# A change to a kernel

A Trainium2 kernel in Tile for eight cores. Each change is traced through the code before it is run; then its result is given, and at the end why.

## The inputs

From the reference program:

~~~python
kernel_name = 'mk_cond_seq_d2_seqx_r4_2e5cb8'
~~~

The reference program's inputs, by name, type and shape, before any split over the cores:

~~~text
x: bfloat16 [2, 1024, 256]
cond_2048: bfloat16 [2, 512]
mask_BxS_ff1: bfloat16 [2, 1024]
mask_BxSx1_fk1: bfloat16 [2, 1024, 1]
L0_cond_norm_w: bfloat16 [256]
L0_cond_norm_b: bfloat16 [256]
L0_cond_q_w: bfloat16 [256, 256]
L0_cond_q_b: bfloat16 [256]
L0_cond_k_w: bfloat16 [256, 256]
L0_cond_k_b: bfloat16 [256]
L0_cond_v_w: bfloat16 [256, 256]
L0_cond_v_b: bfloat16 [256]
L0_cond_emb_w: bfloat16 [512, 512]
L0_cond_emb_b: bfloat16 [512]
L0_cond_sb_norm_w: bfloat16 [256]
L0_cond_sb_norm_b: bfloat16 [256]
L0_cond_out_w: bfloat16 [256, 256]
L0_cond_out_b: bfloat16 [256]
L1_cond_ln_w: bfloat16 [256]
L1_cond_ln_b: bfloat16 [256]
L1_cond_Wq: bfloat16 [256, 256]
L1_cond_bq: bfloat16 [256]
L1_cond_Wk: bfloat16 [256, 256]
L1_cond_bk: bfloat16 [256]
L1_cond_Wv: bfloat16 [256, 256]
L1_cond_bv: bfloat16 [256]
L1_cond_W_emb: bfloat16 [512, 512]
L1_cond_b_emb: bfloat16 [512]
L1_cond_ln2_w: bfloat16 [256]
L1_cond_ln2_b: bfloat16 [256]
L1_cond_W_out: bfloat16 [256, 256]
L1_cond_b_out: bfloat16 [256]
~~~

## The kernel

This version passes the check below. Parts that the changes do not touch are left out, as marked.

~~~python
import math
from contextlib import ExitStack
import ml_dtypes
import numpy as np
from concourse import bass, mybir
from concourse.masks import make_identity
from concourse.kernels.custom_comms.operand import DstId, remote_transfer
from concourse.libnrt import PhysicalAddress, get_dma_mask_from_physical, logical_to_physical_core_id
AF = mybir.ActivationFunctionType
OP = mybir.AluOpType
AX = mybir.AxisListType
ET = mybir.EngineType
F32 = mybir.dt.float32
I32 = mybir.dt.int32
BF = mybir.dt.bfloat16
EPS = 1e-5
SHIFT = 24.0
GROUPS = [list(range(8))]
def input_shard_spec():
    return {
        "x": ("core_a", ("core_b", "hbm"), None),
        "cond_2048": ("core_a", None),
        "mask_BxS_ff1": ("core_a", None),
        "mask_BxSx1_fk1": ("core_a", None, None),
    }
def chip_of(arm):
    rank = arm.logical % 8
    phys = lambda r: logical_to_physical_core_id(arm.logical - rank + r, arm.node_id_4, trn_type="TRN2")
    assert phys(rank) == int(arm) % 128 and all(phys(r) // 8 == phys(rank) // 8 for r in range(8))
    return rank, phys(rank), phys
def run(*gens):
    res = [None] * len(gens)
    live = list(range(len(gens)))
    while live:
        for i in list(live):
            try:
                next(gens[i])
            except StopIteration as e:
                res[i] = e.value
                live.remove(i)
    return res
def stagger(first, second, extras, warm):
    order = [(0, 1), (1, 1), (0, 3), (1, 1), (3, 1), (0, 1), (1, 1), (0, 1), (1, 1), (0, 1), (2, 1), (1, 2), (0, 1), (2, 1), (1, 2)]
    gens = [first, second]
    for i, n in order:
        for _ in range(n):
            extras.pop(0)() if i == 2 else warm() if i == 3 else next(gens[i])
    return run(first, second)
def kernel(tc, ins, outs):
# ... lines 50 to 63 left out
    ):
        def bank(name, dt=F32):
            return psm.tile([128, 512] if dt == F32 else [128, 1024], dt, name=name, tag="m")
        def abank(name, dt=F32):
            return psa.tile([128, 512] if dt == F32 else [128, 1024], dt, name=name, tag="acc")
        def sbank(name, dt=F32):
            return pss.tile([128, 1024] if dt == F32 else [128, 2048], dt, name=name, tag="s")
        wq = wp.tile([128, 2, 256], BF, name="wq")
        wk = wp.tile([128, 2, 256], BF, name="wk")
        wv = wp.tile([128, 2, 256], BF, name="wv")
        ct = wp.tile([128, 8], BF, name="ct")
        pcv = lambda w: w.rearrange("(c p) n -> p c n", p=128)
        par, ind = ct[:, 0:4], ct[:, 4:8]
        identity = wp.tile([128, 128], BF, name="identity")
        make_identity(nc, identity[:])
        ident = identity[:]
        xq = wp.tile([128, 2, 256], BF, name="xq")
        nc.sync.dma_start(out=xq[:], in_=x[0].rearrange("(t p) d -> p t d", p=128))
        nc.scalar.dma_start(out=wk[:], in_=pcv(ins["L0_cond_k_w"][:, :]))
        rows1 = wp.tile([4, 128], BF, name="rows1")
        rowsq = wp.tile([2, 128], BF, name="rowsq")
# ... lines 85 to 89 left out
        rowsm = wp.tile([8, 128], BF, name="rowsm")
        nc.sync.dma_start(out=rowsm[:], in_=ins["mask_BxS_ff1"][0].rearrange("(r p) -> r p", p=128))
        kq = [wp.tile([128, 2, 2, 128], BF, name=f"kq{i}") for i in range(4)]
        vq = [wp.tile([128, 2, 16, 17], BF, name=f"vq{i}") for i in range(4)]
        kvx = ExitStack()
        cckv = kvx.enter_context(tc.collective(replica_groups=GROUPS, shared_outs=[t_[:] for t_ in kq[1:] + vq[1:]], sems=6, alternate_barrier_sems=True))
        def send_quarter(qs, sems):
            for arm in tc.SwitchCoreId([ET.Pool], n=256):
                rank, src, phys = chip_of(arm)
                taken, transfers = 0, []
                for i in range(1, 4):
                    r = (rank & 4) + ((rank - i) & 3)
                    free = get_dma_mask_from_physical(src, phys(r)) & ~taken
                    mask = sum(1 << e for e in [e for e in range(16) if free >> e & 1][:4])
                    taken |= mask
                    to = PhysicalAddress.from_phys(phys(r))
                    transfers.append(remote_transfer(dst_ids=[DstId(rid=to.rid, pnc=to.pnc)], dma_engine_mask=mask, remote_sem=sems[i - 1].sem, src=qs[0][:], dst=qs[i][:]))
                cckv.remote_dma_fused(transfers)
        pid_sp = nc.sync.partition_id()
        nc.sync.dma_start(out=wv[:], in_=pcv(ins["L0_cond_v_w"][:, :]))
        def brow(name):
            t = wp.tile([128, 256], BF, name="b_" + name)
            nc.sync.dma_start(out=t[:], in_=ins[name][:].partition_broadcast(128))
            return t
        vb = brow("L0_cond_v_b")
        rows2 = wp.tile([26, 128], BF, name="rows2")
        r = 0
        rix = {}
        for k, ap_ in [("cond", ins["cond_2048"][0])] + [(k, ins[k][:]) for k in [
                "L0_cond_emb_b", "L0_cond_sb_norm_w", "L0_cond_sb_norm_b",
                "L1_cond_ln_w", "L1_cond_ln_b", "L1_cond_bq", "L1_cond_b_emb", "L1_cond_ln2_w", "L1_cond_ln2_b"]]:
            n = ap_.shape[0] // 128
            nc.sync.dma_start(out=rows2[r:r + n, :], in_=ap_.rearrange("(c p) -> c p", p=128))
            rix[k] = r
            r += n
        m1row = wp.tile([2, 128], BF, name="m1row")
        nc.sync.dma_start(out=m1row[:], in_=ins["mask_BxSx1_fk1"][0, bass.ds((pid_sp & 3) * 256, 256), 0].rearrange("(t p) -> t p", p=128))
        def wload(name, nk):
            t = wp.tile([128, nk, ins[name].shape[1]], BF, name="w_" + name)
            nc.sync.dma_start(out=t[:], in_=pcv(ins[name][:, :]))
            return t
        wo0 = wload("L0_cond_out_w", 2)
        we0 = wload("L0_cond_emb_w", 4)
        ob0 = brow("L0_cond_out_b")
        wk1 = wload("L1_cond_Wk", 2)
        wv1 = wload("L1_cond_Wv", 2)
        we1 = wload("L1_cond_W_emb", 4)
        wq1 = wload("L1_cond_Wq", 2)
        bv1 = brow("L1_cond_bv")
        wo1 = wload("L1_cond_W_out", 2)
        bo1 = brow("L1_cond_b_out")
        zt = wp.tile([128, 512], BF, name="zt")
        nc.vector.memset(zt[:], 0.0)
        pid_v = nc.vector.partition_id()
        act0 = wp.tile([1, 1], F32, name="act0")
        nc.vector.memset(act0[:], 0.0)
        nc.scalar.activation(act0[:], act0[:], AF.Exp)
        v1 = wp.tile([128, 2, 8, 33], BF, name="v1")
        nc.gpsimd.memset(v1[:, :, :, 32:33], 1.0)
        mhalf = wp.tile([128, 2], F32, name="mhalf")
        nc.gpsimd.memset(mhalf[:], -0.5)
        ebase = wp.tile([128, 2], F32, name="ebase")
        nc.gpsimd.memset(ebase[:], math.e)
        def g_rstd(src, name, centre=None):
            s6 = ap.tile([128, 6], F32, name="s6_" + name, tag="s6", bufs=4)
            mv = ap.tile([128, 2], F32, name="mv_" + name, tag="mv", bufs=8)
            ve = ap.tile([128, 1], F32, name="ve_" + name, tag="ve", bufs=4)
            rs = ap.tile([128, 1], F32, name="rs_" + name, tag="rs", bufs=8)
            nc.vector.bn_stats(s6[:], src)
            yield
            nc.vector.bn_aggr(mv[:], s6[:])
            yield
            nc.vector.tensor_scalar(ve[:], mv[:, 1:2], EPS, None, OP.add)
            nc.gpsimd.tensor_tensor(rs[:], ve[:], mhalf[:, 0:1], OP.pow)
            if centre is not None:
                nc.vector.tensor_scalar(centre, src, mv[:, 0:1], None, OP.subtract)
            yield
            return mv[:, 0:1], rs[:]
        def g_diag(src, name):
            xc = ap.tile([128, 256], BF, name="xc_" + name, tag="xc", bufs=4)
            dg = ap.tile([128, 128], BF, name="dg_" + name, tag="dg", bufs=4)
            _, rs = yield from g_rstd(src, name, xc[:])
            nc.vector.tensor_scalar(dg[:], ident, rs, None, OP.mult)
            yield
            return xc, dg
        def g_norm(src, name):
            mean, rs = yield from g_rstd(src, name)
            xh = ap.tile([128, 256], BF, name="xh_" + name, tag="xh", bufs=6)
            nc.vector.tensor_scalar(xh[:], src, mean, rs, OP.subtract, OP.mult)
            yield
            return xh
        def warm(n, name, cols=512):
            w = sbank("warm" + name)
            for _ in range(n):
                nc.tensor.matmul(w[:, 0:cols], lhsT=zt[:, 0:128], rhs=zt[:, 0:cols], start=True, stop=True)
# ... lines 185 to 187 left out
        qp = wp.tile([128, 2, 2, 4, 128], BF, name="qp")
        parb = par.unsqueeze(2).to_broadcast([128, 4, 128])
        warm(7, "0")
        c1 = wp.tile([128, 4], F32, name="c1")
        c1q = wp.tile([128, 2], F32, name="c1q")
        pt = bank("pt_r1", BF)
        nc.tensor.transpose(pt[:, 0:4], rows1[:], ident[0:4, 0:4])
        warm(2, "1", 256)
        mcol = wp.tile([128, 2], F32, name="mcol")
        kw = wp.tile([128, 2], F32, name="kw")
        vbm = wp.tile([128, 2, 256], BF, name="vbm")
        xTo = [[wp.tile([128, 128], BF, name=f"xTo{t}{c}") for c in range(2)] for t in range(2)]
        def v_evac(m, pv):
            nc.vector.scalar_tensor_tensor(vq[0][:, m, :, 0:16], pv.rearrange("p (h d) -> p h d", h=16), mcol[:, m:m + 1], vbm[:, m, :].rearrange("p (h d) -> p h d", h=16), OP.mult, OP.add)
        def own_tp(t, xh, alloc, act):
            tp = [alloc(f"tpo{t}{c}", BF) for c in range(2)]
            for c in range(2):
                nc.tensor.transpose(tp[c][:, 0:128], xh[:, c * 128:c * 128 + 128], ident)
            if act:
                nc.scalar.activation(xTo[t][0][:], tp[0][:, 0:128], AF.Identity, bias=nb(0), scale=nw(0))
            else:
                nc.vector.tensor_scalar(xTo[t][0][:], tp[0][:, 0:128], nw(0), nb(0), OP.mult, OP.add)
            nc.scalar.activation(xTo[t][1][:], tp[1][:, 0:128], AF.Identity, bias=nb(1), scale=nw(1))
        def own_mm(t, c, w, p):
            for k in range(2):
                nc.tensor.matmul(p[:, 0:128], lhsT=w[:, k, c * 128:c * 128 + 128], rhs=xTo[t][k][:], start=k == 0, stop=k == 1)
        def own_qmm(t, c, alloc):
            pq = alloc(f"pqo{t}{c}")
            own_mm(t, c, wq, pq)
            return pq
        def own_qev(t, c, pq):
            nc.vector.scalar_tensor_tensor(qp[:, t, c], pq[:, 0:128].unsqueeze(1).to_broadcast([128, 4, 128]), qb(c), parb, OP.add, OP.mult)
        def own_vmm(t, alloc):
            pv = alloc(f"pvo{t}")
            for k in range(2):
                nc.tensor.matmul(pv[:, 0:256], lhsT=xTo[t][k][:], rhs=wv[:, k, :], start=k == 0, stop=k == 1)
            return pv
        def own_vev(t, pv):
            v_evac(t, pv[:, 0:256])
        def masks():
            pm = bank("pt_m", BF)
            nc.tensor.transpose(pm[:, 0:8], rowsm[:], ident[0:8, 0:8])
            return pm
        def masks1(pm):
            nc.vector.tensor_copy(mcol[:], pm[:, bass.ds((pid_v & 3) * 2, 2)])
        def masks2():
            nc.vector.tensor_tensor(mcol[:], mcol[:], kw[:], OP.mult)
            nc.vector.tensor_copy(vq[0][:, :, :, 16], kw[:].unsqueeze(2).to_broadcast([128, 2, 16]))
        def own_vbm(t):
            nc.vector.tensor_scalar(vbm[:, t, :], vb[:], mcol[:, t:t + 1], 0.0, OP.mult, OP.add)
        seq = [(p, t) for p, t in [(0, 0), (0, 1), (1, 0), (1, 1), (2, 0), (3, 0), (2, 1), (3, 1)]]
        units = [(t, 2 * p + ml, c) for p, t in seq for ml in range(2) for c in range(2)]
        NU = len(units)
# ... lines 241 to 243 left out
        def emit_s(k):
            t, m, c = units[k]
            s = sbank(f"s{k}").rearrange("p (j a n) -> p j a n", j=2, a=4)
            stile[k] = s
            for j in range(2):
                r = slice(64 * j, 64 * j + 64)
                nc.tensor.matmul(s[:, j], lhsT=kq[m // 2][r, c, m % 2, :], rhs=qp[r, t, c], start=True, stop=True)
        def emit_exp(k):
            s = stile.pop(k)
            pe = ap.tile([128, 8, 128], BF, name=f"p{k}", tag="pe", bufs=6)
            nc.scalar.activation(pe[:].rearrange("p a n -> p (a n)"), s.rearrange("p a b n -> p (a b n)"), AF.Exp, bias=-SHIFT)
            return pe
        def emit_pv(k, pe):
            t, m, c = units[k]
            if acc[t] is None:
                acc[t] = abank(f"acc{t}")
            seen[t] += 1
            for j in range(8):
                h = 8 * c + j
                nc.tensor.matmul(acc[t][:, 17 * h:17 * h + 17], lhsT=pe[:, j, :], rhs=vq[m // 2][:, m % 2, h, :], start=seen[t] == 1 and j == 0, stop=seen[t] >= 15, skip_group_check=True)
# ... lines 264 to 275 left out
        pk = sbank("pko00")
# ... lines 277 to 280 left out
        own_qev(0, 0, pq00)
        own_tp(1, xh1, abank, True)
        pk = bank("pko01")
        own_mm(0, 1, wk, pk)
        nc.scalar.activation(kq[0][:, 1, 0, :], pk[:, 0:128], AF.Copy)
        pq01 = own_qmm(0, 1, bank)
        emit_s(0)
        pm = masks()
        pko1 = [abank(f"pko1{c}") for c in range(2)]
        for c in range(2):
            own_mm(1, c, wk, pko1[c])
        pq10 = own_qmm(1, 0, bank)
        own_qev(0, 1, pq01)
        masks1(pm)
        nc.gpsimd.tensor_scalar(kw[:], mcol[:], -1.0, 1.0e6, OP.add, OP.mult)
        nc.gpsimd.tensor_tensor(kw[:], ebase[:], kw[:], OP.pow)
        emit_s(1)
        pv0 = own_vmm(0, bank)
        nc.vector.tensor_copy(kq[0][:, 0, 1, :], pko1[0][:, 0:128])
        nc.vector.tensor_copy(kq[0][:, 1, 1, :], pko1[1][:, 0:128])
        send_quarter(kq, cckv.sems[0:3])
        c2 = wp.tile([128, 28], F32, name="c2")
        c2c = lambda k, c: c2[:, rix[k] + c:rix[k] + c + 1]
        m1c = c2[:, 26:28]
        sc = wp.tile([128, 4], BF, name="sc")
        kmb = wp.tile([128, 2], F32, name="kmb")
        m1k = wp.tile([128, 2], F32, name="m1k")
        k1w = wp.tile([128, 2], F32, name="k1w")
        vbm1 = wp.tile([128, 2, 256], BF, name="vbm1")
        r0 = wp.tile([128, 2, 256], F32, name="r0")
        halves = [wp.tile([128, 4], F32, name=f"hf{i}") for i in range(2)]
        def g_cond():
            pt = bank("pt_r2", BF)
            nc.tensor.transpose(pt[:, 0:26], rows2[:], ident[0:26, 0:26])
            nc.tensor.transpose(pt[:, 26:28], m1row[:], ident[0:2, 0:2])
            nc.vector.tensor_copy(c2[:], pt[:, 0:28])
            yield
            ctn = wp.tile([128, 4], F32, name="ctn")
            cc0 = c2[:, rix["cond"]:rix["cond"] + 4]
            nc.scalar.activation(ctn[:], cc0, AF.Tanh, scale=0.5)
            nc.vector.scalar_tensor_tensor(ctn[:], ctn[:], 1.0, cc0, OP.add, OP.mult)
            nc.vector.tensor_scalar(sc[:], ctn[:], 0.5, None, OP.mult)
            nc.vector.tensor_scalar(kmb[:], m1c, -1.0, 1.0e6, OP.add, OP.mult)
            yield
            for li, (we, kb, kw_, kb2) in enumerate([(we0, "L0_cond_emb_b", "L0_cond_sb_norm_w", "L0_cond_sb_norm_b"), (we1, "L1_cond_b_emb", "L1_cond_ln2_w", "L1_cond_ln2_b")]):
                pe_ = bank("pe_" + kb)
                for j in range(4):
                    for k in range(4):
                        nc.tensor.matmul(pe_[:, j:j + 1], lhsT=we[:, k, j * 128:j * 128 + 128], rhs=sc[:, k:k + 1], start=k == 0, stop=k == 3)
                    if j < 3:
                        yield
                e = wp.tile([128, 4], F32, name="e_" + kb)
                f = 1.0 if li else 0.5
                nc.vector.tensor_tensor(e[:], pe_[:, 0:4], c2[:, rix[kb]:rix[kb] + 4], OP.add)
                g = wp.tile([128, 4], F32, name="g_" + kb)
                hf = halves[li]
                nc.gpsimd.tensor_scalar(g[:, 0:2], e[:, 0:2], f, f, OP.mult, OP.add)
                nc.gpsimd.tensor_scalar(g[:, 2:4], e[:, 2:4], f, 0.0, OP.mult, OP.add)
                nc.gpsimd.tensor_tensor(hf[:, 0:2], g[:, 0:2], c2[:, rix[kw_]:rix[kw_] + 2], OP.mult)
                nc.gpsimd.tensor_tensor(hf[:, 2:4], g[:, 0:2], c2[:, rix[kb2]:rix[kb2] + 2], OP.mult)
                nc.gpsimd.tensor_tensor(hf[:, 2:4], hf[:, 2:4], g[:, 2:4], OP.add)
                yield
        allg = [wp.tile([128, 8, 256], BF, name=f"allg{t}") for t in range(2)]
        r01 = wp.tile([128, 2, 256], F32, name="r01")
        mean256 = wp.tile([128, 128], BF, name="mean256")
        nc.gpsimd.memset(mean256[:], 1.0 / 256)
        blk = wp.tile([128, 128], BF, name="blk")
        lnbb = wp.tile([128, 2, 128], BF, name="lnbb")
        wsc = {w: wp.tile([128, 2, 256], BF, name=f"wsc{w}") for w in "kvq"}
        wfc = {w: wp.tile([128, 2, 256], BF, name=f"wfc{w}") for w in "kvq"}
        qb1 = wp.tile([128, 2], F32, name="qb1")
        bvf = wp.tile([128, 256], F32, name="bvf")
        def g_fold():
            for w, src in (("k", wk1), ("v", wv1), ("q", wq1)):
                for c in range(2):
                    nc.gpsimd.tensor_scalar(wsc[w][:, c, :], src[:, c, :], c2c("L1_cond_ln_w", c), 0.0, OP.mult, OP.add)
            for c in range(2):
                nc.gpsimd.tensor_copy(lnbb[:, c, :], c2c("L1_cond_ln_b", c).to_broadcast([128, 128]))
            nc.gpsimd.tensor_copy(blk[:].rearrange("p (i l) -> p i l", i=4), ind.unsqueeze(2).to_broadcast([128, 4, 32]))
            for t in range(2):
                nc.gpsimd.tensor_tensor(r0[:, t, :], xq[:, t, :], ob0[:], OP.add)
            for t in range(2):
                nc.gpsimd.tensor_tensor(r01[:, t, :], r0[:, t, :], bo1[:], OP.add)
            for t in range(2):
                nc.gpsimd.memset(allg[t][:], 0.0)
            yield
            def centre(w):
                pc = bank("pc_" + w)
                for c in range(2):
                    nc.tensor.matmul(pc[:, 0:256], lhsT=mean256[:], rhs=wsc[w][:, c, :], start=c == 0, stop=c == 1)
                nc.vector.tensor_tensor(wfc[w][:], wsc[w][:], pc[:, 0:256].unsqueeze(1).to_broadcast([128, 2, 256]), OP.subtract)
            for w in "kvq":
                centre(w)
                yield
            pb = bank("pb_v")
            for c in range(2):
                nc.tensor.matmul(pb[:, 0:256], lhsT=lnbb[:, c, :], rhs=wv1[:, c, :], start=c == 0, stop=c == 1)
            for c in range(2):
                for k in range(2):
                    nc.tensor.matmul(pb[:, 256 + c:257 + c], lhsT=wq1[:, k, c * 128:c * 128 + 128], rhs=lnbb[:, k, 0:1], start=k == 0, stop=k == 1)
            nc.vector.tensor_tensor(bvf[:], pb[:, 0:256], bv1[:], OP.add)
            nc.vector.tensor_tensor(qb1[:], pb[:, 256:258], c2[:, rix["L1_cond_bq"]:rix["L1_cond_bq"] + 2], OP.add)
            yield
        def g_tail(yv, rz, H, half, resid, wo, name, dt_out, hidden=False, silu=False):
            if rz is not None:
                dh = 256 // H
                yn = ap.tile([128, 256], F32, name="yn_" + name, tag="yn")
                nc.vector.tensor_tensor(yn[:].rearrange("p (h d) -> p h d", h=H), yv, rz.unsqueeze(2).to_broadcast([128, H, dh]), OP.mult)
                yv = yn[:]
                yield
            xc, dg = yield from g_diag(yv, name)
            if hidden:
                tp = bank("tp_" + name)
                v = [tp[:, 128 * c:128 * c + 128] for c in range(2)]
            else:
                v = [sbank(f"tp{c}_" + name)[:, 0:128] for c in range(2)]
            hs = ap.tile([128, 2, 128], BF, name="hs_" + name, tag="hs")
            for c in range(2):
                nc.tensor.matmul(v[c], lhsT=xc[:, c * 128:c * 128 + 128], rhs=dg[:], start=True, stop=True)
            yield
            if silu:
                for c in range(2):
                    nc.scalar.activation(hs[:, c], v[c], AF.Silu, bias=half[:, 2 + c:3 + c], scale=half[:, c:c + 1])
            elif hidden:
                th = ap.tile([128, 2, 128], F32, name="th_" + name, tag="th")
                u = ap.tile([128, 2, 128], F32, name="u_" + name, tag="u")
                for c in range(2):
                    nc.vector.tensor_scalar(u[:, c], v[c], half[:, c:c + 1], half[:, 2 + c:3 + c], OP.mult, OP.add)
                yield
                nc.scalar.activation(th[:], u[:], AF.Tanh)
                nc.vector.scalar_tensor_tensor(hs[:], th[:], 1.0, u[:], OP.add, OP.mult)
            else:
                th = ap.tile([128, 2, 128], F32, name="th_" + name, tag="th")
                u = ap.tile([128, 2, 128], F32, name="u_" + name, tag="u")
                nc.vector.tensor_scalar(u[:, 1], v[1], half[:, 1:2], half[:, 3:4], OP.mult, OP.add)
                nc.scalar.activation(th[:, 0], v[0], AF.Tanh, bias=half[:, 2:3], scale=half[:, 0:1])
                nc.scalar.activation(th[:, 1], v[1], AF.Tanh, bias=half[:, 3:4], scale=half[:, 1:2])
                nc.vector.tensor_scalar(u[:, 0], v[0], half[:, 0:1], half[:, 2:3], OP.mult, OP.add)
                yield
                for c in range(2):
                    nc.vector.scalar_tensor_tensor(hs[:, c], th[:, c], 1.0, u[:, c], OP.add, OP.mult)
            yield
            po = bank("po_" + name)
            for k in range(2):
                nc.tensor.matmul(po[:, 0:256], lhsT=hs[:, k, :], rhs=wo[:, k, :], start=k == 0, stop=k == 1)
            xo = ap.tile([128, 256], dt_out, name="xo_" + name, tag="xo_" + name)
            nc.vector.tensor_tensor(xo[:], po[:, 0:256], resid, OP.add)
            yield
            return xo, po
        rall = wp.tile([128, 50], F32, name="rall")
        def g_tail0(t, hidden):
            a = acc[t][:, 0:272].rearrange("p (h e) -> p h e", e=17)
            rz = rall[:, 16 * t:16 * t + 16]
            nc.vector.reciprocal(rz, a[:, :, 16])
            yield
            return (yield from g_tail(a[:, :, 0:16], rz, 16, halves[0], r0[:, t, :], wo0, f"t0{t}", BF, hidden))
        eqT = wp.tile([128, 2, 2, 128], BF, name="eqT")
        ek = wp.tile([128, 2, 256], BF, name="ek")
        r1 = wp.tile([128, 2, 256], F32, name="r1")
        rzq = rall[:, 32:48].rearrange("p (t h) -> p t h", t=2)
        attp = [None]
        x1 = [None, None]
        stat = [None, None]
        eq = {}
        def g_front(t):
            name = f"f{t}"
            x1b, po = x1[t]
            xt = ap.tile([128, 2, 128], BF, name="xr_" + name, tag="xr")
            if t == 0:
                tp = bank("tp_" + name, BF)
                for c in range(2):
                    nc.tensor.transpose(tp[:, 128 * c:128 * c + 128], x1b[:, c * 128:c * 128 + 128], ident)
                nc.vector.tensor_copy(xt[:].rearrange("p c n -> p (c n)"), tp[:, 0:256])
                resid1(0)
            else:
                tp = [sbank(f"tp{c}_" + name, BF) for c in range(2)]
                for c in range(2):
                    nc.tensor.transpose(tp[c][:, 0:128], x1b[:, c * 128:c * 128 + 128], ident)
                for c in range(2):
                    nc.scalar.activation(xt[:, c, :], tp[c][:, 0:128], AF.Copy)
            yield
            pk = bank("pk1_" + name)
            pv = sbank("pv1_" + name)
            for w, p in (("k", pk), ("v", pv)):
                for k in range(2):
                    nc.tensor.matmul(p[:, 0:256], lhsT=xt[:, k, :], rhs=wfc[w][:, k, :], start=k == 0, stop=k == 1)
            yield
            mean, rs = yield from g_rstd(x1b[:], name)
            nc.scalar.activation(ek[:, t, :], pk[:, 0:256], AF.Exp, bias=kmb[:, t:t + 1], scale=rs)
            yield
            stat[t] = ap.tile([128, 128], BF, name=f"dg_{name}", tag="dg", bufs=4)
            nc.vector.tensor_scalar(stat[t][:], ident, rs, None, OP.mult)
            nc.vector.scalar_tensor_tensor(v1[:, t, :, 0:32], pv[:, 0:256].rearrange("p (h d) -> p h d", h=8), rs, bvf[:].rearrange("p (h d) -> p h d", h=8), OP.mult, OP.add)
            yield
            for h in range(8):
                c, i = h // 4, h % 4
                nc.tensor.matmul(attp[0][32 * i:32 * i + 32, c * 33:c * 33 + 33], lhsT=ek[:, t, 32 * h:32 * h + 32], rhs=v1[:, t, h, :], start=t == 0 and c == 0, stop=t == 1, skip_group_check=True)
            yield
        def resid1(t):
            nc.vector.tensor_tensor(r1[:, t, :], x1[t][1][:, 0:256], r01[:, t, :], OP.add)
        def g_q1(t):
            x1b, po = x1[t]
            tp = bank(f"tq{t}")
            for c in range(2):
                nc.tensor.matmul(tp[:, 128 * c:128 * c + 128], lhsT=x1b[:, c * 128:c * 128 + 128], rhs=stat[t][:], start=True, stop=True)
            xt = ap.tile([128, 2, 128], BF, name=f"xtq{t}", tag="xtq")
            if t == 0:
                nc.scalar.activation(xt[:].rearrange("p c n -> p (c n)"), tp[:, 0:256], AF.Copy)
            else:
                nc.vector.tensor_copy(xt[:, 0], tp[:, 0:128])
                nc.scalar.activation(xt[:, 1], tp[:, 128:256], AF.Copy)
            yield
            pq = [bank(f"pq1_{t}")] * 2 if t == 0 else [bank(f"pq1_{t}{c}") for c in range(2)]
            for c in range(2):
                for k in range(2):
                    nc.tensor.matmul(pq[c][:, 128 * c:128 * c + 128], lhsT=wfc["q"][:, k, c * 128:c * 128 + 128], rhs=xt[:, k, :], start=k == 0, stop=k == 1)
            for c in range(2):
                nc.scalar.activation(eqT[:, c, t, :], pq[c][:, 128 * c:128 * c + 128], AF.Exp, bias=qb1[:, c:c + 1])
            yield
        def g_qz(t):
            zb = sbank(f"zb{t}")
            for c in range(2):
                nc.tensor.matmul(zb[:, 128 * c:128 * c + 128], lhsT=blk[:], rhs=eqT[:, c, t, :], start=True, stop=True)
            for c in range(2):
                nc.tensor.matmul(zb[:, 512 + 4 * c:512 + 4 * c + 4], lhsT=eqT[:, c, t, :], rhs=ind, start=True, stop=True)
            yield
            rz = ap.tile([128, 2, 128], F32, name=f"rzb{t}", tag="rzb")
            nc.vector.reciprocal(rz[:].rearrange("p c n -> p (c n)"), zb[:, 0:256])
            yield
            nc.vector.tensor_tensor(eqT[:, :, t, :], eqT[:, :, t, :], rz[:], OP.mult)
            nc.vector.reciprocal(rzq[:, t, :], zb[:, 512:520])
            yield
        def g_a():
            x1[0] = yield from g_tail0(0, True)
            yield from g_front(0)
        plan = {}
        def put(k0, g, n):
            for i in range(n):
                plan.setdefault(k0 + i, []).append(g)
        gc, gw = g_cond(), g_fold()
        order = [(10, gc), (12, gc), (13, gc), (14, gc), (15, gc), (16, gc), (12, gw), (17, gw), (18, gw), (19, gw), (20, gw)]
        order += [(21, gc), (22, gc), (24, gc), (25, gc)]
        for k, g in order:
            put(k, g, 1)
        def fill(t, n):
            for o, w in ((272, 240), (272, 64))[:n]:
                nc.tensor.matmul(acc[t][:, o:o + w], lhsT=zt[:, 0:128], rhs=zt[:, 0:w], start=False, stop=False, skip_group_check=True)
        def pfill(tile, n, first=False):
            for i in range(n):
                nc.tensor.matmul(tile[:, 256:512], lhsT=zt[:, 0:128], rhs=zt[:, 0:256], start=first and i == 0, stop=False, skip_group_check=True)
        def wfill(n):
            if wf[1] is None:
                wf[1] = bank("wf1")
            for _ in range(n):
                nc.tensor.matmul(wf[1][:, 0:256], lhsT=zt[:, 0:128], rhs=zt[:, 0:256], start=True, stop=True)
        def step(g, n=1):
            for _ in range(n):
                next(g)
        ga = None
        wf = [None, None]
        pes = {}
        pvs = {0: [], 1: [], 2: [0], 3: [1], 4: [2], 5: [3], 6: [4], 7: [5], 8: [6, 7], 9: [8], 10: [9], 11: [10, 11]}
        for k in range(NU):
# ... lines 544 to 569 left out
            if k < 23:
                for g in plan.get(k, []):
                    next(g, None)
            if k == 23:
                ga = g_a()
            if k == 31:
                attp[0] = abank("attp")
                pfill(attp[0], 1, True)
            if k >= 23:
                step(ga, {23: 3, 24: 2, 25: 1, 26: 1, 27: 1, 28: 1, 29: 1, 30: 2, 31: 2}.get(k, 0))
                for g in plan.get(k, []):
                    next(g, None)
            if k == 28:
                step(ga)
            for _ in range({1: 2, 3: 1}.get(k, 0)):
                if wf[0] is None:
                    wf[0] = bank("wf")
                nc.tensor.matmul(wf[0][:], lhsT=zt[:, 0:128], rhs=zt[:], start=True, stop=True)
            if 2 <= k <= 23 and k not in (3, 8, 11, 17, 18, 19, 20, 22) or 24 <= k <= 29:
                fill(1 if k > 10 else 0, 1 if 19 < k < 24 else 2)
        def g_b():
            x1[1] = yield from g_tail0(1, False)
            yield from g_front(1)
        gb = g_b()
        gq = [g_q1, g_q1]
        gz = [g_qz(0), g_qz(1)]
        def merge(order):
            for w in order.split():
                i, n = w[0], int(w[1:])
                if i == "f":
                    pfill(attp[0], n)
                elif i == "z":
                    step(gz[0], n)
                elif i in "qs":
                    t = i == "s"
                    if gq[t] is g_q1:
                        gq[t] = g_q1(int(t))
                    step(gq[t], n)
                else:
                    step(ga if i == "a" else gb, n)
        merge("f6 b2 a1 b3 f5 a1 a1 f2 b2 b1 q1 f4 b1 f2 b1 q1 b3 f2 z1 b2 z1 z1 f4 b2 s1 b1")
        att = wp.tile([128, 66], F32, name="att")
        nc.vector.tensor_copy(att[:], attp[0][:, 0:66])
        every = wp.tile([128, 4, 66], F32, name="every")
        with tc.collective(replica_groups=GROUPS, shared_outs=[every[:]], sems=1, alternate_barrier_sems=True) as cc:
            for arm in tc.SwitchCoreId([ET.Pool], n=256):
                rank, src, phys = chip_of(arm)
# ... lines 617 to 622 left out
                    transfers.append(remote_transfer(dst_ids=[DstId(rid=to.rid, pnc=to.pnc)], dma_engine_mask=mask, remote_sem=cc.sems[0].sem, src=att[:], dst=every[:, rank & 3, :]))
                cc.remote_dma_fused(transfers)
            cc.wait_inc(cc.sems[0], 16, acquire=[every[:]])
        merge("f3 s1 f5")
        resid1(1)
        step(gz[1])
        nc.scalar.activation(act0[:], act0[:], AF.Silu)
        step(gz[1])
        asum = wp.tile([128, 2, 33], F32, name="asum")
        zs = wp.tile([128, 2], F32, name="zs")
        nc.vector.tensor_reduce(zs[:], every[:].rearrange("p s (c e) -> p c e s", c=2)[:, :, 32, :], axis=AX.X, op=OP.add)
        nc.vector.tensor_reduce(asum[:].rearrange("p a b -> p (a b)"), every[:].rearrange("p s f -> p f s"), axis=AX.X, op=OP.add)
        rk = rall[:, 48:50]
        nc.vector.reciprocal(rk, zs[:])
        abd = wp.tile([128, 2, 128], BF, name="abd")
        indb = ind.unsqueeze(2).to_broadcast([128, 4, 32])
        def make_abd(asum, rk):
            for c in range(2):
                nc.vector.scalar_tensor_tensor(abd[:, c, :].rearrange("p (i l) -> p i l", i=4), asum[:, c, 0:32].unsqueeze(1).to_broadcast([128, 4, 32]), rk[:, c:c + 1], indb, OP.mult, OP.mult)
        make_abd(asum, rk)
        step(gz[1])
        fl = wp.tile([1, 1], F32, name="fl")
        fall = wp.tile([1, 8, 1], F32, name="fall")
        fint = wp.tile([1, 1], I32, name="fint")
        onec = wp.tile([128, 1], BF, name="onec")
        nc.gpsimd.memset(onec[:], 1.0)
        cl = wp.tile([128, 50], F32, name="cl")
        ok = wp.tile([128, 50], F32, name="ok")
        nc.gpsimd.tensor_scalar(cl[:], rall[:], 1e-30, 1e20, OP.max, OP.min)
        def flag0():
            nc.vector.tensor_tensor(ok[:], cl[:], rall[:], OP.is_equal)
        def flag():
            okm = wp.tile([128, 1], BF, name="okm")
            nc.vector.tensor_reduce(okm[:], ok[:], axis=AX.X, op=OP.min)
            pf = abank("pf")
            nc.tensor.matmul(pf[0:1, 0:1], lhsT=okm[:], rhs=onec[:], start=True, stop=True)
            nc.scalar.activation(fl[:], pf[0:1, 0:1], AF.Copy)
            with tc.collective(replica_groups=GROUPS, shared_outs=[fall[:]], sems=1, alternate_barrier_sems=True) as cc:
                inc = cc.remote_dma_broadcast_einops(fall[:], fl[:], remote_sem=cc.sems[0], repeat="R p f -> S p R f")
                cc.wait_inc(cc.sems[0], inc, acquire=[fall[:]])
        of = out.rearrange("b s d -> (b s) d").rearrange("(r t p) d -> t p r d", t=2, p=128)
        py = [None, None]
        def g_out(t, pre="t"):
            py[t] = abank(f"py{pre}{t}")
            for c in range(2):
                nc.tensor.matmul(py[t][:, c * 128:c * 128 + 128], lhsT=eqT[:, c, t, :], rhs=abd[:, c, :], start=True, stop=True)
            yield
            yv = py[t][:, 0:256]
            xo = yield from g_tail(yv.rearrange("p (h d) -> p h d", h=8) if pre == "s" else yv, rzq[:, t, :] if pre == "s" else None, 8, halves[1], r1[:, t, :], wo1, f"{pre}1{t}", BF, silu=True)
            return xo[0]
        def slow():
            pl = pid_v & 4
            onesr = wp.tile([1, 128], BF, name="onesr")
            nc.vector.memset(onesr[:], 1.0)
            mrow = wp.tile([128, 4, 256], BF, name="s_mrow")
            for i in range(4):
                nc.sync.dma_start(out=mrow[:, i, :], in_=ins["mask_BxS_ff1"][0, bass.ds(((pid_sp + i) & 3) * 256, 256)].partition_broadcast(128))
            m1b = wp.tile([128, 256], BF, name="s_m1b")
            nc.sync.dma_start(out=m1b[:], in_=ins["mask_BxSx1_fk1"][0, bass.ds((pid_sp & 3) * 256, 256), 0].partition_broadcast(128))
            bqb = brow("L1_cond_bq")
            mb = wp.tile([128, 1024], F32, name="s_mb")
            nc.vector.tensor_scalar(mb[:], mrow[:].rearrange("p a b -> p (a b)"), -1.0, 1.0e6, OP.add, OP.mult)
            mb1 = wp.tile([128, 256], F32, name="s_mb1")
            nc.vector.tensor_scalar(mb1[:], m1b[:], -1.0, 1.0e6, OP.add, OP.mult)
            kk = wp.tile([128, 2, 256], F32, name="s_kk")
            x1s = []
            for t in range(2):
                nc.gpsimd.tensor_scalar(vbm1[:, t, :], bv1[:], m1c[:, t:t + 1], 0.0, OP.mult, OP.add)
            for t in range(2):
                sacc = abank(f"s_acc{t}")
                z = ap.tile([128, 16], F32, name=f"s_z{t}", tag="s_z")
                for h in range(16):
                    c, j = h // 8, (h % 8) // 4
                    r = slice(64 * j, 64 * j + 64)
                    ps = sbank(f"s_s{t}{h}")
                    for g in range(4):
                        nc.tensor.matmul(ps[:, 256 * g:256 * g + 256], lhsT=qp[r, t, c, h % 4, :], rhs=kq[g][r, c, :, :], start=True, stop=True)
                    sm = ap.tile([128, 1024], F32, name=f"s_m{t}{h}", tag="s_m")
                    nc.vector.tensor_tensor(sm[:], ps[:], mb[:], OP.add)
                    mx = ap.tile([128, 1], F32, name=f"s_x{t}{h}", tag="s_x")
                    nc.vector.tensor_reduce(mx[:], sm[:], axis=AX.X, op=OP.max)
                    nc.vector.tensor_scalar(mx[:], mx[:], -1.0, None, OP.mult)
                    pe = ap.tile([128, 1024], BF, name=f"s_p{t}{h}", tag="s_p")
# ... lines 706 to 709 left out
                    pT = ap.tile([128, 8, 128], BF, name=f"s_pT{t}{h}", tag="s_pT")
# ... lines 711 to 713 left out
                rz = ap.tile([128, 16], F32, name=f"s_rz{t}", tag="s_rz")
                nc.vector.reciprocal(rz[:], z[:])
                x1s.append(run(g_tail(sacc[:, 0:256].rearrange("p (h e) -> p h e", e=16), rz[:], 16, halves[0], r0[:, t, :], wo0, f"s0{t}", F32, True))[0][0])
                xh = run(g_norm(x1s[t][:], f"s_f{t}"))[0]
                xt = [ap.tile([128, 128], BF, name=f"s_xt{t}{c}", tag=f"s_xt{c}") for c in range(2)]
                for c in range(2):
                    tp = bank(f"s_tp{t}{c}", BF)
                    nc.tensor.transpose(tp[:, 0:128], xh[:, c * 128:c * 128 + 128], ident)
                    nc.vector.tensor_scalar(xt[c][:], tp[:, 0:128], c2c("L1_cond_ln_w", c), c2c("L1_cond_ln_b", c), OP.mult, OP.add)
                for c in range(2):
                    pk = bank(f"s_pk{t}{c}")
                    for k in range(2):
                        nc.tensor.matmul(pk[:, 0:128], lhsT=wk1[:, k, c * 128:c * 128 + 128], rhs=xt[k][:], start=k == 0, stop=k == 1)
                    nc.vector.tensor_tensor(kk[:, c, 128 * t:128 * t + 128], pk[:, 0:128], mb1[:, 128 * t:128 * t + 128], OP.add)
                pv = bank(f"s_pv{t}")
                for k in range(2):
                    nc.tensor.matmul(pv[:, 0:256], lhsT=xt[k][:], rhs=wv1[:, k, :], start=k == 0, stop=k == 1)
                nc.vector.scalar_tensor_tensor(v1[:, t, :, 0:32], pv[:, 0:256].rearrange("p (h d) -> p h d", h=8), m1c[:, t:t + 1], vbm1[:, t, :].rearrange("p (h d) -> p h d", h=8), OP.mult, OP.add)
                pq = bank(f"s_pq{t}")
                for k in range(2):
                    nc.tensor.matmul(pq[:, 0:256], lhsT=xt[k][:], rhs=wq1[:, k, :], start=k == 0, stop=k == 1)
                q = ap.tile([128, 8, 32], F32, name=f"s_q{t}", tag="s_q")
                nc.vector.tensor_tensor(q[:].rearrange("p h d -> p (h d)"), pq[:, 0:256], bqb[:], OP.add)
                qm = ap.tile([128, 8], F32, name=f"s_qm{t}", tag="s_qm")
                nc.vector.tensor_reduce(qm[:], q[:], axis=AX.X, op=OP.max)
                nc.vector.tensor_tensor(q[:], q[:], qm[:].unsqueeze(2).to_broadcast([128, 8, 32]), OP.subtract)
                eq = ap.tile([128, 256], BF, name=f"s_eq{t}", tag="s_eq")
                nc.scalar.activation(eq[:], q[:].rearrange("p h d -> p (h d)"), AF.Exp)
                nc.vector.tensor_reduce(qm[:], eq[:].rearrange("p (h d) -> p h d", h=8), axis=AX.X, op=OP.add)
                nc.vector.reciprocal(rzq[:, t, :], qm[:])
                for c in range(2):
                    tp = bank(f"s_tq{t}{c}", BF)
                    nc.tensor.transpose(tp[:, 0:128], eq[:, c * 128:c * 128 + 128], ident)
                    nc.vector.tensor_copy(eqT[:, c, t, :], tp[:, 0:128])
                nc.gpsimd.tensor_tensor(r1[:, t, :], x1s[t][:], bo1[:], OP.add)
            def exchange(dst, src):
                with tc.collective(replica_groups=GROUPS, shared_outs=[dst[:]], sems=1) as cc:
                    inc = cc.remote_dma_broadcast_einops(dst[:], src[:], remote_sem=cc.sems[0], repeat="R p f -> S p R f")
                    cc.wait_inc(cc.sems[0], inc, acquire=[dst[:]])
            km = wp.tile([128, 2], F32, name="s_km")
            nc.vector.tensor_reduce(km[:], kk[:], axis=AX.X, op=OP.max)
            kma = wp.tile([128, 8, 2], F32, name="s_kma")
            exchange(kma, km)
            kmx = wp.tile([128, 2], F32, name="s_kmx")
            nc.vector.tensor_reduce(kmx[:], kma[:, bass.ds(pl, 4), :].rearrange("p s f -> p f s"), axis=AX.X, op=OP.max)
            nc.vector.tensor_scalar(kmx[:], kmx[:], -1.0, None, OP.mult)
            ekT = wp.tile([128, 2, 256], BF, name="s_ekT")
# ... lines 761 to 771 left out
            sats = wp.tile([128, 66], F32, name="s_ats")
            nc.vector.tensor_copy(sats[:], sat[:, 0:66])
            sata = wp.tile([128, 8, 66], F32, name="s_ata")
            exchange(sata, sats)
            ss = wp.tile([128, 2, 33], F32, name="s_ss")
            nc.vector.tensor_reduce(ss[:].rearrange("p a b -> p (a b)"), sata[:, bass.ds(pl, 4), :].rearrange("p s f -> p f s"), axis=AX.X, op=OP.add)
            srk = wp.tile([128, 2], F32, name="s_rk")
# ... lines 779 to 781 left out
            sg = [wp.tile([128, 8, 256], BF, name=f"s_g{t}") for t in range(2)]
# ... lines 783 to 799 left out
        ftot = wp.tile([1, 1], F32, name="ftot")
# ... lines 801 to 806 left out
~~~

## The check

Each version is built for the chip and then run in the instruction-level simulator with its race detector on. The run must end, and the outputs must be finite and agree with the reference within bounds. A version can fail by a data race, a semaphore race, a deadlock, NaN or inf, wrong values, a read of memory that it has not written, or a refusal by the build. The simulator fills memory that was never written with NaN and refuses most reads of bytes that still belong to an earlier tile. Tile gives a tile its slot at its first write; tiles of one tag take their slots in the order in which the code first writes them, while other ready work may be reordered; a deadlock over slots is found when the kernel is built.

## Change 1, to the kernel above

~~~diff
--- before.py
+++ after.py
@@ -112,12 +112,12 @@
             nc.sync.dma_start(out=t[:], in_=ins[name][:].partition_broadcast(128))
             return t
         vb = brow("L0_cond_v_b")
-        rows2 = wp.tile([26, 128], BF, name="rows2")
+        rows2 = wp.tile([24, 128], BF, name="rows2")
         r = 0
         rix = {}
         for k, ap_ in [("cond", ins["cond_2048"][0])] + [(k, ins[k][:]) for k in [
                 "L0_cond_emb_b", "L0_cond_sb_norm_w", "L0_cond_sb_norm_b",
-                "L1_cond_ln_w", "L1_cond_ln_b", "L1_cond_bq", "L1_cond_b_emb", "L1_cond_ln2_w", "L1_cond_ln2_b"]]:
+                "L1_cond_ln_w", "L1_cond_ln_b", "L1_cond_b_emb", "L1_cond_ln2_w", "L1_cond_ln2_b"]]:
             n = ap_.shape[0] // 128
             nc.sync.dma_start(out=rows2[r:r + n, :], in_=ap_.rearrange("(c p) -> c p", p=128))
             rix[k] = r
@@ -136,6 +136,7 @@
         we1 = wload("L1_cond_W_emb", 4)
         wq1 = wload("L1_cond_Wq", 2)
         bv1 = brow("L1_cond_bv")
+        bq1 = brow("L1_cond_bq")
         wo1 = wload("L1_cond_W_out", 2)
         bo1 = brow("L1_cond_b_out")
         zt = wp.tile([128, 512], BF, name="zt")
@@ -299,9 +300,9 @@
         nc.vector.tensor_copy(kq[0][:, 0, 1, :], pko1[0][:, 0:128])
         nc.vector.tensor_copy(kq[0][:, 1, 1, :], pko1[1][:, 0:128])
         send_quarter(kq, cckv.sems[0:3])
-        c2 = wp.tile([128, 28], F32, name="c2")
+        c2 = wp.tile([128, 26], F32, name="c2")
         c2c = lambda k, c: c2[:, rix[k] + c:rix[k] + c + 1]
-        m1c = c2[:, 26:28]
+        m1c = c2[:, 24:26]
         sc = wp.tile([128, 4], BF, name="sc")
         kmb = wp.tile([128, 2], F32, name="kmb")
         m1k = wp.tile([128, 2], F32, name="m1k")
@@ -311,9 +312,9 @@
         halves = [wp.tile([128, 4], F32, name=f"hf{i}") for i in range(2)]
         def g_cond():
             pt = bank("pt_r2", BF)
-            nc.tensor.transpose(pt[:, 0:26], rows2[:], ident[0:26, 0:26])
-            nc.tensor.transpose(pt[:, 26:28], m1row[:], ident[0:2, 0:2])
-            nc.vector.tensor_copy(c2[:], pt[:, 0:28])
+            nc.tensor.transpose(pt[:, 0:24], rows2[:], ident[0:24, 0:24])
+            nc.tensor.transpose(pt[:, 24:26], m1row[:], ident[0:2, 0:2])
+            nc.vector.tensor_copy(c2[:], pt[:, 0:26])
             yield
             ctn = wp.tile([128, 4], F32, name="ctn")
             cc0 = c2[:, rix["cond"]:rix["cond"] + 4]
@@ -348,7 +349,7 @@
         lnbb = wp.tile([128, 2, 128], BF, name="lnbb")
         wsc = {w: wp.tile([128, 2, 256], BF, name=f"wsc{w}") for w in "kvq"}
         wfc = {w: wp.tile([128, 2, 256], BF, name=f"wfc{w}") for w in "kvq"}
-        qb1 = wp.tile([128, 2], F32, name="qb1")
+        bqf = wp.tile([128, 256], F32, name="bqf")
         bvf = wp.tile([128, 256], F32, name="bvf")
         def g_fold():
             for w, src in (("k", wk1), ("v", wv1), ("q", wq1)):
@@ -372,15 +373,12 @@
             for w in "kvq":
                 centre(w)
                 yield
-            pb = bank("pb_v")
-            for c in range(2):
-                nc.tensor.matmul(pb[:, 0:256], lhsT=lnbb[:, c, :], rhs=wv1[:, c, :], start=c == 0, stop=c == 1)
-            for c in range(2):
-                for k in range(2):
-                    nc.tensor.matmul(pb[:, 256 + c:257 + c], lhsT=wq1[:, k, c * 128:c * 128 + 128], rhs=lnbb[:, k, 0:1], start=k == 0, stop=k == 1)
-            nc.vector.tensor_tensor(bvf[:], pb[:, 0:256], bv1[:], OP.add)
-            nc.vector.tensor_tensor(qb1[:], pb[:, 256:258], c2[:, rix["L1_cond_bq"]:rix["L1_cond_bq"] + 2], OP.add)
-            yield
+            for bf, w, b in ((bvf, wv1, bv1), (bqf, wq1, bq1)):
+                pb = bank("pb_" + bf.name)
+                for c in range(2):
+                    nc.tensor.matmul(pb[:, 0:256], lhsT=lnbb[:, c, :], rhs=w[:, c, :], start=c == 0, stop=c == 1)
+                nc.vector.tensor_tensor(bf[:], pb[:, 0:256], b[:], OP.add)
+                yield
         def g_tail(yv, rz, H, half, resid, wo, name, dt_out, hidden=False, silu=False):
             if rz is not None:
                 dh = 256 // H
@@ -461,15 +459,14 @@
             yield
             pk = bank("pk1_" + name)
             pv = sbank("pv1_" + name)
-            for w, p in (("k", pk), ("v", pv)):
+            for w, p in (("k", pk[:, 0:256]), ("v", pv[:, 0:256]), ("q", pv[:, 512:768])):
                 for k in range(2):
-                    nc.tensor.matmul(p[:, 0:256], lhsT=xt[:, k, :], rhs=wfc[w][:, k, :], start=k == 0, stop=k == 1)
+                    nc.tensor.matmul(p, lhsT=xt[:, k, :], rhs=wfc[w][:, k, :], start=k == 0, stop=k == 1)
             yield
             mean, rs = yield from g_rstd(x1b[:], name)
+            stat[t] = rs, pv
             nc.scalar.activation(ek[:, t, :], pk[:, 0:256], AF.Exp, bias=kmb[:, t:t + 1], scale=rs)
             yield
-            stat[t] = ap.tile([128, 128], BF, name=f"dg_{name}", tag="dg", bufs=4)
-            nc.vector.tensor_scalar(stat[t][:], ident, rs, None, OP.mult)
             nc.vector.scalar_tensor_tensor(v1[:, t, :, 0:32], pv[:, 0:256].rearrange("p (h d) -> p h d", h=8), rs, bvf[:].rearrange("p (h d) -> p h d", h=8), OP.mult, OP.add)
             yield
             for h in range(8):
@@ -480,35 +477,23 @@
             nc.vector.tensor_tensor(r1[:, t, :], x1[t][1][:, 0:256], r01[:, t, :], OP.add)
         def g_q1(t):
             x1b, po = x1[t]
-            tp = bank(f"tq{t}")
+            q = ap.tile([128, 8, 32], F32, name=f"q{t}", tag="q")
+            flat = q[:].rearrange("p h d -> p (h d)")
+            nc.vector.scalar_tensor_tensor(flat, stat[t][1][:, 512:768], stat[t][0], bqf[:], OP.mult, OP.add)
+            yield
+            e = ap.tile([128, 8, 32], BF, name=f"eq{t}", tag="eq")
+            nc.scalar.activation(e[:].rearrange("p h d -> p (h d)"), flat, AF.Exp)
+            yield
+            z = ap.tile([128, 8], F32, name=f"qz{t}", tag="qz")
+            nc.vector.tensor_reduce(z[:], e[:], axis=AX.X, op=OP.add)
+            nc.vector.reciprocal(rzq[:, t, :], z[:])
+            yield
+            nc.vector.tensor_tensor(e[:], e[:], rzq[:, t, :].unsqueeze(2).to_broadcast([128, 8, 32]), OP.mult)
+            tp = bank(f"tq{t}", BF)
             for c in range(2):
-                nc.tensor.matmul(tp[:, 128 * c:128 * c + 128], lhsT=x1b[:, c * 128:c * 128 + 128], rhs=stat[t][:], start=True, stop=True)
-            xt = ap.tile([128, 2, 128], BF, name=f"xtq{t}", tag="xtq")
-            if t == 0:
-                nc.scalar.activation(xt[:].rearrange("p c n -> p (c n)"), tp[:, 0:256], AF.Copy)
-            else:
-                nc.vector.tensor_copy(xt[:, 0], tp[:, 0:128])
-                nc.scalar.activation(xt[:, 1], tp[:, 128:256], AF.Copy)
-            yield
-            pq = [bank(f"pq1_{t}")] * 2 if t == 0 else [bank(f"pq1_{t}{c}") for c in range(2)]
-            for c in range(2):
-                for k in range(2):
-                    nc.tensor.matmul(pq[c][:, 128 * c:128 * c + 128], lhsT=wfc["q"][:, k, c * 128:c * 128 + 128], rhs=xt[:, k, :], start=k == 0, stop=k == 1)
-            for c in range(2):
-                nc.scalar.activation(eqT[:, c, t, :], pq[c][:, 128 * c:128 * c + 128], AF.Exp, bias=qb1[:, c:c + 1])
-            yield
-        def g_qz(t):
-            zb = sbank(f"zb{t}")
-            for c in range(2):
-                nc.tensor.matmul(zb[:, 128 * c:128 * c + 128], lhsT=blk[:], rhs=eqT[:, c, t, :], start=True, stop=True)
-            for c in range(2):
-                nc.tensor.matmul(zb[:, 512 + 4 * c:512 + 4 * c + 4], lhsT=eqT[:, c, t, :], rhs=ind, start=True, stop=True)
-            yield
-            rz = ap.tile([128, 2, 128], F32, name=f"rzb{t}", tag="rzb")
-            nc.vector.reciprocal(rz[:].rearrange("p c n -> p (c n)"), zb[:, 0:256])
-            yield
-            nc.vector.tensor_tensor(eqT[:, :, t, :], eqT[:, :, t, :], rz[:], OP.mult)
-            nc.vector.reciprocal(rzq[:, t, :], zb[:, 512:520])
+                nc.tensor.transpose(tp[:, 128 * c:128 * c + 128], e[:, 4 * c:4 * c + 4, :].rearrange("p h d -> p (h d)"), ident)
+            yield
+            nc.scalar.activation(eqT[:, :, t, :], tp[:, 0:256].rearrange("p (c n) -> p c n", c=2), AF.Copy)
             yield
         def g_a():
             x1[0] = yield from g_tail0(0, True)
@@ -518,8 +503,8 @@
             for i in range(n):
                 plan.setdefault(k0 + i, []).append(g)
         gc, gw = g_cond(), g_fold()
-        order = [(10, gc), (12, gc), (13, gc), (14, gc), (15, gc), (16, gc), (12, gw), (17, gw), (18, gw), (19, gw), (20, gw)]
-        order += [(21, gc), (22, gc), (24, gc), (25, gc)]
+        order = [(10, gc), (12, gc), (13, gc), (14, gc), (15, gc), (16, gc), (12, gw), (17, gw), (18, gw), (19, gw), (20, gw), (21, gw)]
+        order += [(22, gc), (23, gc), (24, gc), (25, gc)]
         for k, g in order:
             put(k, g, 1)
         def fill(t, n):
@@ -585,21 +570,18 @@
                 if wf[0] is None:
                     wf[0] = bank("wf")
                 nc.tensor.matmul(wf[0][:], lhsT=zt[:, 0:128], rhs=zt[:], start=True, stop=True)
-            if 2 <= k <= 23 and k not in (3, 8, 11, 17, 18, 19, 20, 22) or 24 <= k <= 29:
+            if 2 <= k <= 23 and k not in (3, 8, 11, 17, 18, 19, 20, 21) or 24 <= k <= 29:
                 fill(1 if k > 10 else 0, 1 if 19 < k < 24 else 2)
         def g_b():
             x1[1] = yield from g_tail0(1, False)
             yield from g_front(1)
         gb = g_b()
         gq = [g_q1, g_q1]
-        gz = [g_qz(0), g_qz(1)]
         def merge(order):
             for w in order.split():
                 i, n = w[0], int(w[1:])
                 if i == "f":
                     pfill(attp[0], n)
-                elif i == "z":
-                    step(gz[0], n)
                 elif i in "qs":
                     t = i == "s"
                     if gq[t] is g_q1:
@@ -607,7 +589,7 @@
                     step(gq[t], n)
                 else:
                     step(ga if i == "a" else gb, n)
-        merge("f6 b2 a1 b3 f5 a1 a1 f2 b2 b1 q1 f4 b1 f2 b1 q1 b3 f2 z1 b2 z1 z1 f4 b2 s1 b1")
+        merge("f6 b2 a1 b3 f5 a1 q1 a1 f2 b2 b1 q1 f4 b1 q1 f2 b1 b3 q1 f2 b2 q1 f4 b2 s1 b1")
         att = wp.tile([128, 66], F32, name="att")
         nc.vector.tensor_copy(att[:], attp[0][:, 0:66])
         every = wp.tile([128, 4, 66], F32, name="every")
@@ -623,11 +605,10 @@
                     transfers.append(remote_transfer(dst_ids=[DstId(rid=to.rid, pnc=to.pnc)], dma_engine_mask=mask, remote_sem=cc.sems[0].sem, src=att[:], dst=every[:, rank & 3, :]))
                 cc.remote_dma_fused(transfers)
             cc.wait_inc(cc.sems[0], 16, acquire=[every[:]])
-        merge("f3 s1 f5")
+        merge("f2 s1")
         resid1(1)
-        step(gz[1])
+        merge("s1 f2 s1 f4 s1 f2")
         nc.scalar.activation(act0[:], act0[:], AF.Silu)
-        step(gz[1])
         asum = wp.tile([128, 2, 33], F32, name="asum")
         zs = wp.tile([128, 2], F32, name="zs")
         nc.vector.tensor_reduce(zs[:], every[:].rearrange("p s (c e) -> p c e s", c=2)[:, :, 32, :], axis=AX.X, op=OP.add)
@@ -640,7 +621,6 @@
             for c in range(2):
                 nc.vector.scalar_tensor_tensor(abd[:, c, :].rearrange("p (i l) -> p i l", i=4), asum[:, c, 0:32].unsqueeze(1).to_broadcast([128, 4, 32]), rk[:, c:c + 1], indb, OP.mult, OP.mult)
         make_abd(asum, rk)
-        step(gz[1])
         fl = wp.tile([1, 1], F32, name="fl")
         fall = wp.tile([1, 8, 1], F32, name="fall")
         fint = wp.tile([1, 1], I32, name="fint")
@@ -679,7 +659,6 @@
                 nc.sync.dma_start(out=mrow[:, i, :], in_=ins["mask_BxS_ff1"][0, bass.ds(((pid_sp + i) & 3) * 256, 256)].partition_broadcast(128))
             m1b = wp.tile([128, 256], BF, name="s_m1b")
             nc.sync.dma_start(out=m1b[:], in_=ins["mask_BxSx1_fk1"][0, bass.ds((pid_sp & 3) * 256, 256), 0].partition_broadcast(128))
-            bqb = brow("L1_cond_bq")
             mb = wp.tile([128, 1024], F32, name="s_mb")
             nc.vector.tensor_scalar(mb[:], mrow[:].rearrange("p a b -> p (a b)"), -1.0, 1.0e6, OP.add, OP.mult)
             mb1 = wp.tile([128, 256], F32, name="s_mb1")
@@ -733,7 +712,7 @@
                 for k in range(2):
                     nc.tensor.matmul(pq[:, 0:256], lhsT=xt[k][:], rhs=wq1[:, k, :], start=k == 0, stop=k == 1)
                 q = ap.tile([128, 8, 32], F32, name=f"s_q{t}", tag="s_q")
-                nc.vector.tensor_tensor(q[:].rearrange("p h d -> p (h d)"), pq[:, 0:256], bqb[:], OP.add)
+                nc.vector.tensor_tensor(q[:].rearrange("p h d -> p (h d)"), pq[:, 0:256], bq1[:], OP.add)
                 qm = ap.tile([128, 8], F32, name=f"s_qm{t}", tag="s_qm")
                 nc.vector.tensor_reduce(qm[:], q[:], axis=AX.X, op=OP.max)
                 nc.vector.tensor_tensor(q[:], q[:], qm[:].unsqueeze(2).to_broadcast([128, 8, 32]), OP.subtract)
~~~

### Trace

1. Hunks in order.
 - `rows2` shrinks to 24 rows, and the `L1_cond_bq` entry leaves the row list.
 - `bq1 = brow("L1_cond_bq")` is added, an SBUF tile `[128,256]` BF.
 - `c2` has 26 columns, and `m1c` is `c2[:, 24:26]`.
 - `g_cond` transposes 24 rows plus 2 rows.
 - `qb1` becomes `bqf [128,256]` F32.
 - `g_fold` builds `bvf` and `bqf` in a loop of two PSUM tiles (tag m).
 - `g_front` adds q matmuls into `pv[:, 512:768]` (tag s), and `stat[t]` is now `(rs, pv)`.
 - `g_q1` is rewritten in token-major form with tags q, eq, qz and one bank `tq{t}`. `g_qz` goes.
 - `plan` and the `fill` condition are shifted.
 - Both merge strings change, and the `step(gz[1])` calls go.
 - `slow` uses `bq1`.

2. Row arithmetic. The code reads four `cond` columns and four columns for each `kb`. It reads two each for sb_norm_w, sb_norm_b, ln_w, ln_b, ln2_w and ln2_b. The rows are cond 0-3, emb_b 4-7, norm_w 8-9, norm_b 10-11, ln_w 12-13, ln_b 14-15, b_emb 16-19, ln2_w 20-21 and ln2_b 22-23. That sums to 24. `pt[:, 24:26]` starts at byte 48, a 4-byte boundary, with an even count, so the narrow transpose writes each element in its place. `nc.vector.tensor_copy(c2[:], pt[:, 0:26])` covers every column. No printed line still reads `rix["L1_cond_bq"]` or `qb1`.

3. `bqf`: is the bias the same number as before? With `lhsT=lnbb[:, c, :]` every output row is the sum over k of ln_b[k]·wq1[k,n], and `b` is the broadcast `bq1`. So `bqf[p,n]` equals the old `qb1` entry for feature n. `lnbb` is written in the first step of `g_fold`, before this use. `tensor_tensor` has one PSUM input and one SBUF input. `bf.name` reads the name of the tile created with `name="bvf"` or `name="bqf"`; tensor handles carry a name.

4. Generator counts for the plan. `g_fold` yields once after setup, three times for the centres and twice in the loop, so 6; `order` gives gw at 12, 17, 18, 19, 20 and 21, also 6. `g_cond` yields 2 + 2·4 = 10; gc sits at 10, 12-16 and 22-25, which is 10. The first gw step at k=12 reads `c2c`, written by gc at k=10. Entry 23 is not lost: the `k >= 23` branch also walks `plan.get(k, [])`. `bqf` is ready in code order at k=21, and its first reader comes after the loop. `halves[1]` is finished at k=25, before `g_out`.

5. The fill shift. k=21 drops out and k=22 comes in, both with `fill(1, 1)`, which writes zeros to columns 272:512 of `acc[1]` with `start=False`. The accumulators use columns 0:272 only. The zeros neither clear bits nor touch those columns.

6. The q matmuls. `pv` is `[128, 1024]` F32, 4 KiB, so two banks. Column 512 is byte 2048, the start of the second bank. The v group in bank 0 and the q group in bank 1 each have their own `start`, and the zero region is one bank, so neither clears the other. Each output lies within one bank.

7. Steps of `ga`. Yields of `g_tail0(0, True)`: reciprocal 1, yn 2, rstd 3-5, dg 6, matmuls 7, u 8, hs 9, xo 10. Yields of `g_front`: xt 11, pk/pv 12, rstd 13-15, ek 16, v1 17, att 18. The loop advances 3+2+1+1+1+1+1+2+2 = 14, plus one at k=28, so 15. In the merge the first `a1` sets `stat[0]` and ek (16), the next `a1` gives v1 (17), then comes `q1`, and the last `a1` gives att (18). `stat[0]` is therefore set before its reader.

8. Steps of `gb`, also 18 yields. b2+b3 = 5, b2 b1 = 8, b1 = 9, b1 = 10, b3 = 13, b2 = 15, b2 = 17, and after `s1` the final b1 = 18. `stat[1]` is set at 16, and the first `s1` comes after 17. The new `g_q1` has five yields (q, exp, sum, transpose, copy). The string holds five q1. The s steps are one in this merge, one in `"f2 s1"` and three in the last merge, so five. Both final ACT copies into `eqT` are emitted, ahead of the Silu preload and `g_out`.

9. Tag s: `pv` now lives until the first `g_q1` step. For t=0, is another s tile first written in between? It is allocated at k=30. The next printed s tiles are `tp0_t01` and `tp1_t01` at b7. `q1` runs when gb stands at 5, so the read precedes them in code. For t=1, pv is allocated at b12 and no s tile follows before the first `s1`. The rs tag has bufs=8, and at most one newer rs is made meanwhile.

10. Tag m is the tighter place. `po_t01` (b10) is held until `resid1(1)`, and `pk1_f1` (b12) until ek at b16. The fourth q1 allocates `tq0` after b13, while both are held. The psm count is left out; suppose two. `tq0` then needs the slot of `pk1_f1`, and its own ACT copy (fifth q1) is written before the ek Exp of b16. Is that a cycle? Only if ACT kept code order.

11. The ek Exp of t=1 needs `pk1_f1`, `kmb` and its rs, and rs comes from `x1b`. None of these depends on `tq0` or on `eqT`. Tile may move ready work ahead of the blocked transposes, and the tag order (po_t01, pk1_f1, tq0) is respected because both earlier tiles are already written. Once ek has run, the slot is free and `tq0` proceeds. With more slots the question vanishes. The later `tq1` finds `tq0` with only its copy outstanding. No cycle is formed.

12. Operands of `g_q1`. `scalar_tensor_tensor` takes one PSUM tensor, `[128,1]` F32 rs and SBUF `bqf`; the VectorE limit of one tensor input from PSUM in the Trainium skill (PSUM page) holds. The Exp reads F32 and writes BF in SBUF. The reduce over 32 gives `[128,8]` F32, then the reciprocal goes into `rzq`. The product is in place, element for element, with both inputs starting at partition 0. The BF transposes go into a BF PSUM view at columns 0 and 128, 128 elements each, on even boundaries; the second clears bits, not data. The copy writes `eqT[:, c, t, n]` from column 128c+n.

13. Value. Before, columns of x were scaled by rs and multiplied by centred `wfc["q"]`; now rs·(xW) + bias is the same expression, as rs is per token and centring is in the weights. Heads 4c..4c+3 of 32 features form chunk c, as `abd` expects. `eqT` is normalised before the transpose, matching `g_out` with no rz. `rzq` for both t is written before `cl` reads `rall`.

14. Removed blocks. `blk` is still written and no longer read, which is harmless. `slow` (partly left out) reads `bq1` as it read `bqb`. Its DMA stands outside the conditional. The SBUF changes largely offset each other.

15. Weighing: nothing found leads to a failure. The riskiest new access is `tq0` on tag m between `pk1_f1` and its Exp, closed by `nc.scalar.activation(ek[:, t, :], pk[:, 0:256], ...)`, which needs nothing from `tq0`. The longer life of `pv` is closed by the place of the first `q1`. The forecast is a pass, with some residue for unseen pool sizes.

Verdict before the run: it passes the check (chance of passing: 83 in 100).

### Result

The version deadlocked.

~~~text
concourse.bass_interp.DeadlockException: Deadlock detected!
Tile tq0_1553 (needed by I-1554, InstMatmult from kernel.py::494) is waiting for a slot of tag 'm' of pool 'psm' (bufs=2); all of that tag's slots are held by pk1_f1_1539, po_t01_1527.
If the tiles on a line above must be live at the same time, raise bufs= for their tag or give some of them another tag.
Core 0, ins I-1555, InstMatmult from kernel.py::494 deadlocked waiting for instruction I-1554, InstMatmult from kernel.py::494 to start in instruction I-1555
Core 0, ins I-1556, InstMatmult from kernel.py::515 deadlocked waiting for instruction I-1555, InstMatmult from kernel.py::494 to start in instruction I-1556
Core 0, ins I-1557, InstMatmult from kernel.py::515 deadlocked waiting for instruction I-1556, InstMatmult from kernel.py::515 to start in instruction I-1557
Core 0, ins I-1561, InstActivation from kernel.py::496 deadlocked waiting for instruction I-1555, InstMatmult from kernel.py::494 to complete in instruction I-1561
Core 0, ins I-1561, InstActivation from kernel.py::496 deadlocked waiting for instruction I-1554, InstMatmult from kernel.py::494 to complete in instruction I-1561
Core 0, ins I-1562, InstMatmult from kernel.py::515 deadlocked waiting for instruction I-1557, InstMatmult from kernel.py::515 to start in instruction I-1562
Core 0, ins I-1566, InstActivation from kernel.py::468 deadlocked waiting for instruction I-1561, InstActivation fro
~~~

## Trying a fix

Step 10 describes this cycle, wrongly dismissed in step 11: `tq0` lacks a slot beside `po_t01` and `pk1_f1` (bufs=2), while Exp I-1566 stands behind copy I-1561. The merge string is at fault; `tq0` must be written and copied before `b3` creates `pk1_f1`.

~~~diff
--- before.py
+++ after.py
@@ -590,5 +590,5 @@
                 else:
                     step(ga if i == "a" else gb, n)
-        merge("f6 b2 a1 b3 f5 a1 q1 a1 f2 b2 b1 q1 f4 b1 q1 f2 b1 b3 q1 f2 b2 q1 f4 b2 s1 b1")
+        merge("f6 b2 a1 b3 f5 a1 q1 a1 f2 b2 b1 q1 f4 b1 q1 f2 b1 q1 q1 b3 f2 b2 f4 b2 s1 b1")
         att = wp.tile([128, 66], F32, name="att")
         nc.vector.tensor_copy(att[:], attp[0][:, 0:66])
~~~

At the fourth q step `po_t01` is the only unfinished tile of tag m, since the Exp of `pk1_f0` came at a16. The fifth step copies `tq0` out before `pk1_f1` needs its slot. The five q steps and 18 gb steps remain. `tq1` comes after `resid1(1)`, so it has a slot. The residue is a second fault hidden behind the deadlock, in the numbers or in lines left out; the patch itself adds no tile. Chance of passing: 88 in 100.

The patched version passed the check.

The run confirms that the new order of steps builds and that the outputs agree; the patched version was not run on a chip. Moving the fourth and fifth `q1` ahead of `b3` cures the fault. The "must" of the try is too strict. By the code, emitting the ACT copy, the fifth `q1`, after the Exp of step 16 would also break the cycle, even with the transposes left where they were; this was not tried.

## Why change 1 failed

The rule that decides is order on one engine: the Exp and the ACT copy share no data, yet in this build the Exp queues behind the copy, which the merge emits first. The message shows I-1566 from line 468 waiting for I-1561 from line 496, and I-1561 waiting for the transposes from line 494. Counted from the hunk headers, line 468 is the Exp that releases `pk1_f1` and line 496 is the copy of `tq0`. Before the change, `tq0` and `pq1_0` were first written when `gb` stood at 8 and 10, and their ACT readers were emitted in the same steps, ahead of `pk1_f1`.

On a chip. The build stops while the instructions are being ordered, so no program exists and nothing reaches a chip.

The trace in hindsight. Step 11 went wrong after step 10 had set out the whole cycle. "Tile may move ready work ahead of the blocked transposes" took for granted that the Exp would overtake an earlier ACT copy; in this build the Exp keeps its place behind that copy.

Step 10 only supposed two slots, and step 11 leaned on "With more slots the question vanishes". The printed code fixes the count. `po_t01` is held until `resid1(1)`, and so through the whole use of `pk1_f1`; that takes two `m` banks. `acc0` with `acc1` needs two of `acc`. The pair `v = [sbank(f"tp{c}_" + name)...]` needs two `s` tiles of two banks each. That makes 2 + 2 + 4 = 8, all the banks PSUM has.

Comparing the two merge strings would have shown that `tq0` moved from before `pk1_f1` to after it. Step 15 named the right access but closed it with data independence alone. The step counts of `ga` and `gb` in steps 7 and 8 hold.

To carry over. When a change moves a tile's first write past other tiles of its tag, list the holders at that point. Where the order on the engines is fixed, check that at least one slot is freed in time: its releasing instruction, and all that this instruction waits for, should stand on their own engines ahead of every instruction that needs the new tile. Having no data dependence on the new tile does not show that the release will be moved forward.
